# First full version of the chunked, hand-synchronised kernel: two graph convolutions, four skip-LSTM levels, two residual layer norms and the split-adjacency convolution

A Trainium2 kernel in raw Bass, reviewed for correctness before it was run.

## The reference

~~~python
import numpy as np
import jax
import jax.numpy as jnp
def _softmax(x, axis=-1):
    return jax.nn.softmax(x, axis=axis)
def _gelu(x):
    return jax.nn.gelu(x, approximate=True)
def _silu(x):
    return jax.nn.silu(x)
def _sigmoid(x):
    return jax.nn.sigmoid(x)
def _layernorm(x, axis=-1, eps=1e-05):
    m = jnp.mean(x, axis=axis, keepdims=True)
    v = jnp.var(x, axis=axis, keepdims=True)
    return (x - m) / jnp.sqrt(v + eps)
def _scatter_add(tgt, idx, src, axis=0):
    return tgt.at[idx].add(src)
def _segment_sum(src, seg, n):
    return jax.ops.segment_sum(src, seg, n)
kernel_name = 'mk_adj_resnorm_d2_adj_r2_0a1044'
def setup_inputs(seed: int=0):
    np.random.seed(seed)
    _w = jnp.asarray
    def _rec_inputs():
        import jax
        import jax.numpy as jnp
        _gk = jax.random.key(seed)
        x = -0.000125 + 0.9999 * jax.random.normal(jax.random.fold_in(_gk, 1), (128, 128, 128), jnp.float32)
        _w = (1.0 + jnp.arange(128, dtype=jnp.float32)) ** (-0.5)
        _w = _w / _w.mean()
        _pij = jnp.clip(0.03125 * _w[:, None] * _w[None, :], 0.0, 1.0)
        _a = jax.random.uniform(jax.random.fold_in(_gk, 2), (128, 128)) < _pij
        _a = jnp.logical_or(_a, jnp.swapaxes(_a, -1, -2))
        _a = jnp.logical_or(_a, jnp.eye(128, dtype=bool))
        _af = _a.astype(jnp.float32)
        _af = _af * jax.random.uniform(jax.random.fold_in(_gk, 3), (128, 128), jnp.float32, 0.05, 0.000488281)
        adj = _af
        return (x, adj)
    x, adj = _rec_inputs()
    def _L0_gnn_setup():
        import jax, jax.numpy as jnp
        import numpy as np
        B, T, D, H = (64, 1024, 128, 128)
        MAX_SKIP = 4
        def _lstm_last(Wih, Whh, bih, bhh, xs):
            N, _, Hd = xs.shape
            bias = bih + bhh
            def step(carry, x_t):
                h, c = carry
                g = x_t @ Wih.T + h @ Whh.T + bias
                i, f, gg, o = jnp.split(g, 4, axis=-1)
                c = jax.nn.sigmoid(f) * c + jax.nn.sigmoid(i) * jnp.tanh(gg)
                h = jax.nn.sigmoid(o) * jnp.tanh(c)
                return ((h, c), None)
            init = (jnp.zeros((N, Hd), xs.dtype), jnp.zeros((N, Hd), xs.dtype))
            (h_last, _), _ = jax.lax.scan(step, init, jnp.swapaxes(xs, 0, 1))
            return h_last
        key = jax.random.key(seed)
        ks = jax.random.split(key, 8)
        s = 0.05
        x = jax.random.normal(ks[0], (B, T, D), jnp.float32)
        adj = jax.random.uniform(ks[1], (T, T), jnp.float32) / T
        Wg0 = jax.random.normal(ks[2], (D, H), jnp.float32) * s
        bg0 = jnp.zeros((H,), jnp.float32)
        Wg1 = jax.random.normal(ks[3], (H, H), jnp.float32) * s
        bg1 = jnp.zeros((H,), jnp.float32)
        Wih = jax.random.normal(ks[4], (MAX_SKIP, 4 * H, H), jnp.float32) * s
        Whh = jax.random.normal(ks[5], (MAX_SKIP, 4 * H, H), jnp.float32) * s
        bih = jax.random.normal(ks[6], (MAX_SKIP, 4 * H), jnp.float32) * s
        bhh = jax.random.normal(ks[7], (MAX_SKIP, 4 * H), jnp.float32) * s
        return dict(x=x, adj=adj, Wg0=Wg0, bg0=bg0, Wg1=Wg1, bg1=bg1, Wih=Wih, Whh=Whh, bih=bih, bhh=bhh)
    _L0_gnn_all = _L0_gnn_setup()
    _L0_gnn_in = {k: v for k, v in _L0_gnn_all.items() if k in ('Wg0', 'bg0', 'Wg1', 'bg1', 'Wih', 'Whh', 'bih', 'bhh')}
    del _L0_gnn_all
    def _L1_gnn_setup():
        import jax, jax.numpy as jnp
        import numpy as np
        B, J, F_IN, F_OUT = (8192, 17, 128, 128)
        key = jax.random.key(seed)
        k1, k2, k3, k4 = jax.random.split(key, 4)
        gain = 1.414
        bound = gain * np.sqrt(6.0 / (F_IN + F_OUT))
        W = jax.random.uniform(k2, (3, F_IN, F_OUT), dtype=jnp.float32, minval=-bound, maxval=bound)
        stdv = 1.0 / np.sqrt(F_OUT)
        bias = jax.random.uniform(k4, (F_OUT,), dtype=jnp.float32, minval=-stdv, maxval=stdv)
        return {'x': jax.random.normal(k1, (B, J, F_IN), dtype=jnp.float32), 'W': W, 'adj': jax.random.uniform(k3, (J, J), dtype=jnp.float32), 'bias': bias}
    _L1_gnn_all = _L1_gnn_setup()
    _L1_gnn_in = {k: v for k, v in _L1_gnn_all.items() if k in ('W', 'bias')}
    del _L1_gnn_all
    return {'x': x, 'adj': adj, 'L0_gnn_Wg0': _L0_gnn_in['Wg0'], 'L0_gnn_bg0': _L0_gnn_in['bg0'], 'L0_gnn_Wg1': _L0_gnn_in['Wg1'], 'L0_gnn_bg1': _L0_gnn_in['bg1'], 'L0_gnn_Wih': _L0_gnn_in['Wih'], 'L0_gnn_Whh': _L0_gnn_in['Whh'], 'L0_gnn_bih': _L0_gnn_in['bih'], 'L0_gnn_bhh': _L0_gnn_in['bhh'], 'L1_gnn_W': _L1_gnn_in['W'], 'L1_gnn_bias': _L1_gnn_in['bias']}
def reference(x, adj, L0_gnn_Wg0, L0_gnn_bg0, L0_gnn_Wg1, L0_gnn_bg1, L0_gnn_Wih, L0_gnn_Whh, L0_gnn_bih, L0_gnn_bhh, L1_gnn_W, L1_gnn_bias):
    import jax
    import jax.numpy as jnp
    def _L0_gnn_ref(x, adj, Wg0, bg0, Wg1, bg1, Wih, Whh, bih, bhh):
        import jax, jax.numpy as jnp
        import numpy as np
        B, T, D, H = (64, 1024, 128, 128)
        MAX_SKIP = 4
        def _lstm_last(Wih, Whh, bih, bhh, xs):
            N, _, Hd = xs.shape
            bias = bih + bhh
            def step(carry, x_t):
                h, c = carry
                g = x_t @ Wih.T + h @ Whh.T + bias
                i, f, gg, o = jnp.split(g, 4, axis=-1)
                c = jax.nn.sigmoid(f) * c + jax.nn.sigmoid(i) * jnp.tanh(gg)
                h = jax.nn.sigmoid(o) * jnp.tanh(c)
                return ((h, c), None)
            init = (jnp.zeros((N, Hd), xs.dtype), jnp.zeros((N, Hd), xs.dtype))
            (h_last, _), _ = jax.lax.scan(step, init, jnp.swapaxes(xs, 0, 1))
            return h_last
        h = jax.nn.relu(jnp.einsum('ts,bsh->bth', adj, x @ Wg0 + bg0))
        h = jax.nn.relu(jnp.einsum('ts,bsh->bth', adj, h @ Wg1 + bg1))
        Bv, Tv, Hd = h.shape
        for p in range(1, MAX_SKIP + 1):
            nw = Tv // p
            wins = h[:, :nw * p, :].reshape(Bv * nw, p, Hd)
            last = _lstm_last(Wih[p - 1], Whh[p - 1], bih[p - 1], bhh[p - 1], wins)
            idx = jnp.arange(nw) * p + (p - 1)
            h = h.at[:, idx, :].set(last.reshape(Bv, nw, Hd))
        return h
    def _L1_gnn_ref(x, W, adj, bias):
        import jax, jax.numpy as jnp
        import numpy as np
        B, J, F_IN, F_OUT = (8192, 17, 128, 128)
        adj_0 = jnp.diag(jnp.diagonal(adj))
        adj_1 = jnp.triu(adj, k=1)
        adj_2 = jnp.tril(adj, k=-1)
        h = jnp.einsum('bjf,kfo->kbjo', x, W)
        out = jnp.einsum('ij,bjo->bio', adj_0, h[0]) + jnp.einsum('ij,bjo->bio', adj_1, h[1]) + jnp.einsum('ij,bjo->bio', adj_2, h[2])
        return out + bias[None, None, :]
    x = _layernorm(x + _L0_gnn_ref(x, adj, L0_gnn_Wg0, L0_gnn_bg0, L0_gnn_Wg1, L0_gnn_bg1, L0_gnn_Wih, L0_gnn_Whh, L0_gnn_bih, L0_gnn_bhh), axis=-1)
    x = _layernorm(x + _L1_gnn_ref(x, L1_gnn_W, adj, L1_gnn_bias), axis=-1)
    return x
_drawn_inputs = setup_inputs
def setup_inputs(seed=0):
    import zlib
    import numpy as np
    out = dict(_drawn_inputs(seed))
    spreads = {'L0_gnn_bg0': (0.0, 0.8), 'L0_gnn_bg1': (0.0, 0.8)}
    factors = {'L0_gnn_Wg0': 8.0,
     'L0_gnn_Wg1': 8.0,
     'L0_gnn_Wih': 8.0,
     'L0_gnn_Whh': 8.0,
     'L0_gnn_bih': 2.76,
     'L0_gnn_bhh': 2.811}
    for name, (base, spread) in spreads.items():
        noise = np.random.default_rng([zlib.crc32(name.encode()), seed]).standard_normal(out[name].shape)
        drawn = base * np.exp(spread * noise) if base else spread * noise
        out[name] = jnp.asarray(drawn.astype(out[name].dtype))
    for name, factor in factors.items():
        out[name] = (out[name] * factor).astype(out[name].dtype)
    return out
~~~

## The kernel

A first version; none has passed the check yet.

The batch is cut into eight chunks of 16. A five-segment software pipeline runs the LSTM levels of one chunk beside the graph convolution of the next chunk and the norms and second layer of the previous one. Every engine walks the same stage list, and each wait value comes from a running table of increments. PSUM is used as two halves of four banks, handed back and forth slot by slot. LSTM levels 2 to 4 use fp16 high and low pairs with weights scaled by 64, so that fast matmuls keep nearly fp32 accuracy.

~~~python
import concourse.bass as bass
from concourse import mybir
from contextlib import ExitStack
B, T, D = 128, 128, 128
LEVELS = 4
CB = 16
CHUNKS = B // CB
CT = CB * T
STREAMS = 2
SB = CB // STREAMS
BANK = 512
WSCALE = 64.0
EPS = 1e-5
GI, GF, GG, GO = range(4)
def steps(p, s, stream):
    return [("L", p, s, stream, part) for part in range(SB * T // BANK if p == 1 else 1)]
def gate_list(stage):
    return (GG, GI, GO) if stage[2] == 0 else (GG, GI, GF, GO)
def body(gcn, post):
    def g(name):
        return [(name,)] if gcn else []
    def q(*name):
        return [name] if post else []
    def l(p, s, a):
        return steps(p, s, a)
    return (g("loadx") + q("T", 0) + l(1, 0, 0) + q("T", 1) + [("loadr",)] + l(1, 0, 1) + q("norm1")
            + g("gZ") + l(2, 0, 0) + g("gH1") + l(2, 0, 1) + l(2, 1, 0) + g("gY") + l(2, 1, 1) + g("gH2")
            + l(3, 0, 0) + q("K", 0) + l(3, 0, 1) + l(3, 1, 0) + q("K", 1) + l(3, 1, 1)
            + l(3, 2, 0) + q("K", 2) + l(3, 2, 1) + l(4, 0, 0) + q("K", 3) + l(4, 0, 1)
            + l(4, 1, 0) + q("O", 0) + l(4, 1, 1) + l(4, 2, 0) + q("O", 1) + l(4, 2, 1)
            + l(4, 3, 0) + q("norm2") + l(4, 3, 1))
PROLOGUE = [("loadx",), ("gZ",), ("gH1",), ("gY",), ("gH2",)]
EPILOGUE = [("T", 0), ("T", 1), ("norm1",), ("K", 0), ("K", 1), ("K", 2), ("K", 3), ("O", 0), ("O", 1),
            ("norm2",)]
NO_PSUM = ("loadx", "loadr", "norm1", "norm2")
ADDS = {
    "loadx": {"xg_loaded": 16},
    "loadr": {"xr_loaded": 16},
    "gZ": {"for_act": 1, "z_ready": 1},
    "gH1": {"for_dve": 1, "h1_ready": 1},
    "gY": {"for_dve": 1, "y_ready": 1},
    "gH2": {"for_act": 1, "h2_ready": 1},
    "T": {"for_dve": 1, "u_ready": 1},
    "K": {"for_act": 1, "zk_ready": 1},
    "O": {"for_dve": 1, "v_ready": 1},
    "norm1": {"var_ready": 1, "rstd_ready": 1, "xn_ready": 1, "r_ready": 1, "dve_order": 7},
    "norm2": {"var_ready": 1, "rstd_ready": 1, "out_ready": 1, "stored": 16, "dve_order": 7},
}
READ_BY = {"gZ": "z_ready", "gH1": "h1_ready", "gY": "y_ready", "gH2": "h2_ready", "T": "u_ready",
           "K": "zk_ready", "O": "v_ready", "L": "acts"}
def adds(stage):
    if stage[0] != "L":
        return ADDS[stage[0]]
    n = len(gate_list(stage))
    return {"gates": n, "acts": n, "c_ready": 1, "tanhc": 1, "h_done": 1, "dve_order": 4 if stage[2] else 2}
NAMES = sorted({n for a in ADDS.values() for n in a} | set(adds(("L", 1, 1, 0, 0))))
class Segment:
    def __init__(self, stages, turns, chunk, before):
        self.stages, self.turns, self.chunk = stages, turns, chunk
        self.start = before.end() if before else dict.fromkeys(NAMES, 0)
        self.before = before
        self.through = []
        now = dict(self.start)
        for stage in stages:
            for name, n in adds(stage).items():
                now[name] += n
            self.through.append(dict(now))
        self.per_turn = {n: now[n] - self.start[n] for n in NAMES}
        self.slots = [k for k, s in enumerate(stages) if s[0] not in NO_PSUM]
        assert len(self.slots) % 2 == 0
    def end(self):
        return {n: self.start[n] + self.turns * self.per_turn[n] for n in NAMES}
    def half(self, k):
        return self.slots.index(k) % 2
def make_segments():
    segs = [Segment(PROLOGUE, 1, 0, None)]
    segs.append(Segment(body(True, False), 1, 0, segs[-1]))
    segs.append(Segment(body(True, True), CHUNKS - 2, 1, segs[-1]))
    segs.append(Segment(body(False, True), 1, CHUNKS - 1, segs[-1]))
    segs.append(Segment(EPILOGUE, 1, CHUNKS, segs[-1]))
    return segs
def build(nc, x, adj_t, w_ih, w_hh, b_ih, b_hh, wg0, bg0, wg1, bg1, w_l1, b_l1, out):
    fp32, fp16 = mybir.dt.float32, mybir.dt.float16
    ALU, ACT = mybir.AluOpType, mybir.ActivationFunctionType
    segments = make_segments()
    ctx = ExitStack()
    with ctx:
        def sb(name, shape, dt=fp32):
            return ctx.enter_context(nc.sbuf_tensor(name, shape, dt))
        def sem(name):
            return ctx.enter_context(nc.semaphore(name))
        adj_sb = sb("adj_sb", [T, T])
        adj3 = sb("adj3", [T, 3, T])
        wg0_sb = sb("wg0_sb", [D, D])
        wg1_sb = sb("wg1_sb", [D, D])
        wl1_sb = sb("wl1_sb", [D, 3, D])
        wih_sb = sb("wih_sb", [D, LEVELS, 4, D])
        whh_sb = sb("whh_sb", [D, LEVELS - 1, 4, D])
        wih_hi = sb("wih_hi", [D, LEVELS - 1, 4, D], fp16)
        wih_lo = sb("wih_lo", [D, LEVELS - 1, 4, D], fp16)
        whh_hi = sb("whh_hi", [D, LEVELS - 1, 4, D], fp16)
        whh_lo = sb("whh_lo", [D, LEVELS - 1, 4, D], fp16)
        bih_sb = sb("bih_sb", [D, LEVELS, 4])
        bhh_sb = sb("bhh_sb", [D, LEVELS, 4])
        gate_bias = sb("gate_bias", [D, LEVELS, 4])
        bg0_rows = sb("bg0_rows", [T, D])
        bg1_rows = sb("bg1_rows", [T, D])
        bl1_rows = sb("bl1_rows", [T, D])
        bias1 = sb("bias1", [D, T])
        neg_bias1 = sb("neg_bias1", [D, T])
        bias2 = sb("bias2", [T, D])
        ident = sb("ident", [D, D], fp16)
        minus_half = sb("minus_half", [T, CB])
        xg = sb("xg", [T, CB, D])
        xr = sb("xr", [T, CB, D])
        z = sb("z", [D, CB, T])
        h1 = sb("h1", [D, CB, T])
        y = sb("y", [T, CB, D])
        h2 = sb("h2", [D, CB, T])
        h_hi = sb("h_hi", [D, CB, T], fp16)
        h_lo = sb("h_lo", [D, CB, T], fp16)
        u = sb("u", [T, CB, D])
        xn = sb("xn", [T, CB, D])
        r = sb("r", [T, CB, D])
        zk = sb("zk", [D, CB, 3, T])
        v = sb("v", [T, CB, D])
        stats = sb("stats", [T, CB, 6])
        mean = sb("mean", [T, CB])
        diff = sb("diff", [T, CB])
        var = sb("var", [T, CB])
        rstd = sb("rstd", [T, CB])
        gate = [[sb(f"gate{n}_{g}", [D, BANK]) for g in range(4)] for n in range(2)]
        tanh_c = [sb(f"tanh_c{n}", [D, BANK]) for n in range(2)]
        h_new = [sb(f"h_new{n}", [D, BANK]) for n in range(2)]
        cell = [sb(f"cell{a}", [D, BANK]) for a in range(STREAMS)]
        prev_hi = [sb(f"prev_hi{a}", [D, BANK], fp16) for a in range(STREAMS)]
        prev_lo = [sb(f"prev_lo{a}", [D, BANK], fp16) for a in range(STREAMS)]
        ps = ctx.enter_context(nc.psum_tensor("ps", [128, 2, 4, BANK], fp32))
        S = {name: sem(name) for name in NAMES}
        w_loaded = sem("w_loaded")
        masks_made = sem("masks_made")
        split_done = sem("split_done")
        bias_ps = sem("bias_ps")
        bias_made = sem("bias_made")
        WLOADS = 13
        def value(seg, n, name, k=None):
            at = seg.start[name] if k is None else seg.through[k][name]
            return at if n is None else n * seg.per_turn[name] + at
        def find(seg, k, *stage):
            at = seg.stages.index(stage)
            assert at < k
            return at
        def walk(eng, run):
            for seg in segments:
                if seg.turns == 1:
                    for k, stage in enumerate(seg.stages):
                        run(seg, None, k, stage)
                else:
                    with eng.Fori(0, seg.turns) as n:
                        for k, stage in enumerate(seg.stages):
                            run(seg, n, k, stage)
        def lstm_index(seg, k):
            return sum(s[0] == "L" for s in seg.stages[:k])
        def windows(stage):
            return SB * (T // stage[1]) if stage[1] > 1 else BANK
        def positions(arr, stage):
            _, p, s, stream, part = stage
            if p == 1:
                b0 = stream * SB + part * (BANK // T)
                return arr[:, b0:b0 + BANK // T, :]
            n = T // p
            part_of = arr[:, stream * SB:(stream + 1) * SB, 0:n * p]
            return part_of.rearrange("h b (w s) -> h b w s", s=p)[:, :, :, s]
        def shaped(ap, stage):
            return ap[:, 0:windows(stage)].rearrange("h (b w) -> h b w", w=T // stage[1])
        block = ctx.enter_context(nc.Block())
        @block.sync
        def _(sp):
            for dst, src in ((adj_sb[:, :], adj_t), (wg0_sb[:, :], wg0), (bg0_rows[:, :], bg0),
                             (wg1_sb[:, :], wg1), (bg1_rows[:, :], bg1)):
                sp.dma_start(dst, src).then_inc(w_loaded, 16)
            def run(seg, n, k, stage):
                chunk = seg.chunk if n is None else n + seg.chunk
                if stage == ("loadx",):
                    ahead = 0 if seg is segments[0] else 1
                    if ahead:
                        sp.wait_ge(S["z_ready"], value(seg, n, "z_ready"))
                    sp.dma_start(xg[:, :, :], x[:, bass.ds((chunk + ahead) * CB, CB), :]
                                 ).then_inc(S["xg_loaded"], 16)
                elif stage == ("loadr",):
                    if seg.chunk:
                        sp.wait_ge(S["u_ready"], value(seg, n, "u_ready", k))
                    sp.dma_start(xr[:, :, :], x[:, bass.ds(chunk * CB, CB), :]).then_inc(S["xr_loaded"], 16)
                elif stage == ("norm2",):
                    sp.wait_ge(S["out_ready"], value(seg, n, "out_ready", k))
                    sp.dma_start(out[:, bass.ds((chunk - 1) * CB, CB), :], v[:, :, :]
                                 ).then_inc(S["stored"], 16)
            first = segments[0]
            run(first, None, 0, first.stages[0])
            for dst, src in ((wih_sb[:, :, :, :], w_ih), (bih_sb[:, :, :], b_ih), (bhh_sb[:, :, :], b_hh),
                             (whh_sb[:, :, :, :], w_hh), (wl1_sb[:, :, :], w_l1), (bl1_rows[:, :], b_l1)):
                sp.dma_start(dst, src).then_inc(w_loaded, 16)
            for seg in segments[1:]:
                if seg.turns == 1:
                    for k, stage in enumerate(seg.stages):
                        run(seg, None, k, stage)
                else:
                    with sp.Fori(0, seg.turns) as n:
                        for k, stage in enumerate(seg.stages):
                            run(seg, n, k, stage)
            sp.wait_ge(S["stored"], segments[-1].end()["stored"])
        FIRST_LOADS, ALL_LOADS = 5 * 16, 11 * 16
        @block.gpsimd
        def _(pool):
            nc.gpsimd.memset(ident[:, :], 0.0).then_inc(masks_made, 1)
            nc.gpsimd.memset(minus_half[:, :], -0.5).then_inc(masks_made, 1)
            pool.wait_ge(masks_made, 1)
            nc.gpsimd.affine_select(out=ident[:, :], in_=ident[:, :], compare_op=ALU.not_equal, fill=1.0,
                                    base=0, pattern=[[-1, D]], channel_multiplier=1).then_inc(masks_made, 1)
            pool.wait_ge(w_loaded, FIRST_LOADS)
            for part, (op, sign) in enumerate(((ALU.is_equal, 1), (ALU.is_gt, 1), (ALU.is_gt, -1))):
                nc.gpsimd.affine_select(out=adj3[:, part, :], in_=adj_sb[:, :], compare_op=op, fill=0.0,
                                        base=0, pattern=[[-sign, T]],
                                        channel_multiplier=sign).then_inc(masks_made, 1)
            pool.wait_ge(w_loaded, ALL_LOADS)
            def run(seg, n, k, stage):
                if stage in (("norm1",), ("norm2",)):
                    pool.wait_ge(S["var_ready"], value(seg, n, "var_ready", k))
                    nc.gpsimd.tensor_tensor(out=rstd[:, :], in0=var[:, :], in1=minus_half[:, :],
                                            op=ALU.pow).then_inc(S["rstd_ready"], 1)
                if stage == ("norm1",):
                    pool.wait_ge(S["xn_ready"], value(seg, n, "xn_ready", k))
                    nc.gpsimd.tensor_tensor(out=r[:, :, :], in0=xn[:, :, :],
                                            in1=bl1_rows[:, :].unsqueeze(1).broadcast_to([T, CB, D]),
                                            op=ALU.add).then_inc(S["r_ready"], 1)
            pool.wait_ge(masks_made, 6)
            walk(pool, run)
        @block.scalar
        def _(act):
            def run(seg, n, k, stage):
                kind = stage[0]
                if kind in ("gZ", "gH2", "K"):
                    act.wait_ge(S["for_act"], value(seg, n, "for_act", k))
                    half = seg.half(k)
                if kind == "gZ":
                    nc.scalar.activation(z[:, :, :], ps[:, half, :, :].rearrange("d q (b t) -> d (q b) t", t=T),
                                         ACT.Copy).then_inc(S["z_ready"], 1)
                elif kind == "gH2":
                    nc.scalar.activation(h2[:, :, :], ps[:, half, :, :].rearrange("d q (b t) -> d (q b) t", t=T),
                                         ACT.Relu).then_inc(S["h2_ready"], 1)
                elif kind == "K":
                    b0 = 4 * stage[1]
                    nc.scalar.activation(zk[:, b0:b0 + 4, :, :].rearrange("d b k t -> d b (k t)"),
                                         ps[:, half, :, 0:3 * T], ACT.Copy).then_inc(S["zk_ready"], 1)
                elif kind == "L":
                    _, p, s, stream, part = stage
                    unit, half, w = lstm_index(seg, k) % 2, seg.half(k), windows(stage)
                    gates = gate_list(stage)
                    before = value(seg, n, "h_done", k)
                    if not (seg.start["h_done"] == 0 and lstm_index(seg, k) < 2):
                        act.wait_ge(S["h_done"], before - 2)
                    ready = value(seg, n, "gates", k)
                    for j, g in enumerate(gates):
                        act.wait_ge(S["gates"], ready - len(gates) + 1 + j)
                        nc.scalar.activation(gate[unit][g][:, 0:w], ps[:, half, g, 0:w],
                                             ACT.Tanh if g == GG else ACT.Sigmoid,
                                             bias=gate_bias[:, p - 1, g:g + 1],
                                             scale=1.0 if p == 1 else 1.0 / WSCALE).then_inc(S["acts"], 1)
                    act.wait_ge(S["c_ready"], value(seg, n, "c_ready", k))
                    nc.scalar.activation(tanh_c[unit][:, 0:w], cell[stream][:, 0:w],
                                         ACT.Tanh).then_inc(S["tanhc"], 1)
            act.wait_ge(split_done, 6)
            walk(act, run)
        @block.vector
        def _(dve):
            dve.wait_ge(bias_ps, 1)
            nc.vector.tensor_copy(bias1[:, :], ps[:, 0, 0, 0:T]).then_inc(bias_made, 1)
            nc.vector.tensor_scalar(neg_bias1[:, :], ps[:, 0, 0, 0:T], -1.0, None, ALU.mult).then_inc(bias_made, 1)
            dve.wait_ge(bias_ps, 2)
            nc.vector.tensor_tensor(out=bias2[:, :], in0=ps[:, 1, 0, 0:D], in1=bg1_rows[:, :],
                                    op=ALU.add).then_inc(bias_made, 1)
            dve.wait_ge(bias_made, 3)
            dve.wait_ge(w_loaded, ALL_LOADS)
            nc.vector.tensor_tensor(out=gate_bias[:, :, :], in0=bih_sb[:, :, :], in1=bhh_sb[:, :, :],
                                    op=ALU.add).then_inc(split_done, 1)
            for level in range(LEVELS - 1):
                pass
            pairs = ((wih_sb[:, 1:LEVELS, :, :], wih_hi, wih_lo), (whh_sb[:, :, :, :], whh_hi, whh_lo))
            flat = "k p g n -> k (p g n)"
            for w, hi, lo in pairs:
                nc.vector.tensor_scalar(hi[:, :, :, :].rearrange(flat), w.rearrange(flat), WSCALE, None,
                                        ALU.mult).then_inc(split_done, 1)
            dve.wait_ge(split_done, 3)
            for w, hi, lo in pairs:
                nc.vector.scalar_tensor_tensor(out=lo[:, :, :, :].rearrange(flat), in0=w.rearrange(flat),
                                               scalar=WSCALE, in1=hi[:, :, :, :].rearrange(flat),
                                               op0=ALU.mult, op1=ALU.subtract).then_inc(split_done, 1)
            dve.wait_ge(split_done, 5)
            nc.vector.memset(mean[:, :], 0.0).then_inc(split_done, 1)
            dve.wait_ge(split_done, 6)
            def normalise(seg, n, k, src, dst, done):
                base = value(seg, n, "dve_order", k) - 7
                count = [0]
                def link(ins, wait=True):
                    count[0] += 1
                    ins.then_inc(S["dve_order"], 1)
                    if wait:
                        dve.wait_ge(S["dve_order"], base + count[0])
                for b in range(CB):
                    last = nc.vector.bn_stats(stats[:, b, :], src[:, b, :])
                link(last)
                even, odd = stats[:, :, 1], stats[:, :, 4]
                link(nc.vector.tensor_tensor(out=diff[:, :], in0=even, in1=odd, op=ALU.subtract), False)
                link(nc.vector.tensor_tensor(out=mean[:, :], in0=even, in1=odd, op=ALU.add), False)
                link(nc.vector.tensor_tensor(out=var[:, :], in0=stats[:, :, 2], in1=stats[:, :, 5], op=ALU.add))
                link(nc.vector.tensor_tensor(out=diff[:, :], in0=diff[:, :], in1=diff[:, :], op=ALU.mult), False)
                link(nc.vector.tensor_scalar(var[:, :], var[:, :], 1.0 / D, EPS, ALU.mult, ALU.add), False)
                link(nc.vector.tensor_scalar(mean[:, :], mean[:, :], 0.5, None, ALU.mult))
                nc.vector.scalar_tensor_tensor(out=var[:, :], in0=diff[:, :], scalar=0.25, in1=var[:, :],
                                               op0=ALU.mult, op1=ALU.add).then_inc(S["var_ready"], 1)
                dve.wait_ge(S["rstd_ready"], value(seg, n, "rstd_ready", k))
                for b in range(CB):
                    last = nc.vector.tensor_scalar(dst[:, b, :], src[:, b, :], mean[:, b:b + 1], rstd[:, b:b + 1],
                                                   ALU.subtract, ALU.mult)
                last.then_inc(S[done], 1)
            def run(seg, n, k, stage):
                kind = stage[0]
                if kind in ("gH1", "gY", "T", "O"):
                    dve.wait_ge(S["for_dve"], value(seg, n, "for_dve", k))
                    half = seg.half(k)
                    whole = ps[:, half, :, :].rearrange("d q (b t) -> d (q b) t", t=T)
                if kind == "gH1":
                    nc.vector.tensor_tensor(out=h1[:, :, :], in0=whole,
                                            in1=neg_bias1[:, :].unsqueeze(1).broadcast_to([D, CB, T]),
                                            op=ALU.max).then_inc(S["h1_ready"], 1)
                elif kind == "gY":
                    nc.vector.tensor_tensor(out=y[:, :, :], in0=whole,
                                            in1=bias2[:, :].unsqueeze(1).broadcast_to([T, CB, D]),
                                            op=ALU.add).then_inc(S["y_ready"], 1)
                elif kind == "T":
                    b0 = stage[1] * SB
                    dve.wait_ge(S["xr_loaded"], value(seg, n, "xr_loaded"))
                    nc.vector.tensor_tensor(out=u[:, b0:b0 + SB, :], in0=whole[:, 0:SB, :],
                                            in1=xr[:, b0:b0 + SB, :], op=ALU.add).then_inc(S["u_ready"], 1)
                elif kind == "norm1":
                    dve.wait_ge(S["u_ready"], value(seg, n, "u_ready", k))
                    normalise(seg, n, k, u, xn, "xn_ready")
                elif kind == "O":
                    b0 = stage[1] * SB
                    dve.wait_ge(S["r_ready"], value(seg, n, "r_ready", k))
                    if seg.start["out_ready"] or n is not None:
                        dve.wait_ge(S["stored"], value(seg, n, "stored"))
                    nc.vector.tensor_tensor(out=v[:, b0:b0 + SB, :], in0=whole[:, 0:SB, :],
                                            in1=r[:, b0:b0 + SB, :], op=ALU.add).then_inc(S["v_ready"], 1)
                elif kind == "norm2":
                    dve.wait_ge(S["v_ready"], value(seg, n, "v_ready", k))
                    normalise(seg, n, k, v, v, "out_ready")
                elif kind == "L":
                    _, p, s, stream, part = stage
                    unit, w = lstm_index(seg, k) % 2, windows(stage)
                    gates = gate_list(stage)
                    g_ = [t[:, 0:w] for t in gate[unit]]
                    c, tc, h = cell[stream][:, 0:w], tanh_c[unit][:, 0:w], h_new[unit][:, 0:w]
                    acts = value(seg, n, "acts", k)
                    order = value(seg, n, "dve_order", k)
                    dve.wait_ge(S["acts"], acts - len(gates) + 2)
                    if s == 0:
                        nc.vector.tensor_tensor(out=c, in0=g_[GI], in1=g_[GG], op=ALU.mult).then_inc(S["c_ready"], 1)
                    else:
                        nc.vector.tensor_tensor(out=g_[GG], in0=g_[GI], in1=g_[GG],
                                                op=ALU.mult).then_inc(S["dve_order"], 1)
                        dve.wait_ge(S["acts"], acts - 1)
                        nc.vector.tensor_tensor(out=c, in0=g_[GF], in1=c, op=ALU.mult).then_inc(S["dve_order"], 1)
                        dve.wait_ge(S["dve_order"], order - 2)
                        nc.vector.tensor_tensor(out=c, in0=c, in1=g_[GG], op=ALU.add).then_inc(S["c_ready"], 1)
                    last_step = s == p - 1
                    if last_step:
                        hi, lo = positions(h_hi, stage), positions(h_lo, stage)
                    else:
                        hi, lo = shaped(prev_hi[stream], stage), shaped(prev_lo[stream], stage)
                    dve.wait_ge(S["acts"], acts)
                    dve.wait_ge(S["tanhc"], value(seg, n, "tanhc", k))
                    nc.vector.tensor_tensor(out=h, in0=g_[GO], in1=tc, op=ALU.mult).then_inc(S["dve_order"], 1)
                    dve.wait_ge(S["dve_order"], order - 1)
                    h = shaped(h_new[unit], stage)
                    nc.vector.tensor_copy(hi, h).then_inc(S["dve_order"], 1)
                    dve.wait_ge(S["dve_order"], order)
                    nc.vector.tensor_tensor(out=lo, in0=h, in1=hi, op=ALU.subtract).then_inc(S["h_done"], 1)
            walk(dve, run)
        @block.tensor
        def _(pe):
            pe.wait_ge(w_loaded, FIRST_LOADS)
            nc.tensor.matmul(ps[:, 0, 0, 0:T], bg0_rows[:, :], adj_sb[:, :], start=True, stop=True).then_inc(bias_ps, 1)
            pe.wait_ge(bias_made, 2)
            nc.tensor.matmul(ps[:, 1, 0, 0:D], bias1[:, :], wg1_sb[:, :], start=True, stop=True).then_inc(bias_ps, 1)
            pe.wait_ge(bias_made, 3)
            def free_half(seg, n, k):
                slot = seg.slots.index(k)
                if slot >= 2:
                    at = seg.slots[slot - 2]
                    name = READ_BY[seg.stages[at][0]]
                    pe.wait_ge(S[name], value(seg, n, name, at))
                elif seg.before:
                    prior = seg.before
                    name = READ_BY[prior.stages[prior.slots[slot - 2]][0]]
                    back = value(seg, n, name)
                    later = sum(adds(prior.stages[at]).get(name, 0) for at in prior.slots[slot - 2:][1:])
                    pe.wait_ge(S[name], back - later)
            def run(seg, n, k, stage):
                kind = stage[0]
                if kind in NO_PSUM:
                    return
                half = seg.half(k)
                free_half(seg, n, k)
                whole = ps[:, half, :, :].rearrange("d q (b t) -> d (q b) t", t=T)
                if kind == "gZ":
                    pe.wait_ge(S["xg_loaded"], value(seg, n, "xg_loaded", k))
                    for b in range(CB):
                        last = nc.tensor.matmul(whole[:, b, :], xg[:, b, :], adj_sb[:, :], start=True, stop=True)
                    last.then_inc(S["for_act"], 1)
                elif kind == "gH1":
                    pe.wait_ge(S["z_ready"], value(seg, n, "z_ready", k))
                    for q in range(4):
                        last = nc.tensor.matmul(ps[:, half, q, :], wg0_sb[:, :], z[:, 4 * q:4 * q + 4, :],
                                                start=True, stop=True)
                    last.then_inc(S["for_dve"], 1)
                elif kind == "gY":
                    pe.wait_ge(S["h1_ready"], value(seg, n, "h1_ready", k))
                    for b in range(CB):
                        last = nc.tensor.matmul(whole[:, b, :], h1[:, b, :], wg1_sb[:, :], start=True, stop=True)
                    last.then_inc(S["for_dve"], 1)
                elif kind == "gH2":
                    pe.wait_ge(S["y_ready"], value(seg, n, "y_ready", k))
                    for b in range(CB):
                        last = nc.tensor.matmul(whole[:, b, :], y[:, b, :], adj_sb[:, :], start=True, stop=True)
                    last.then_inc(S["for_act"], 1)
                elif kind == "T":
                    pe.wait_ge(S["h_done"], value(seg, n, "h_done") - (1 if stage[1] == 0 else 0))
                    for j in range(SB):
                        b = stage[1] * SB + j
                        nc.tensor.matmul(whole[:, j, :], h_hi[:, b, :], ident[:, :], start=True, stop=False)
                        last = nc.tensor.matmul(whole[:, j, :], h_lo[:, b, :], ident[:, :], start=False, stop=True)
                    last.then_inc(S["for_dve"], 1)
                elif kind == "K":
                    pe.wait_ge(S["xn_ready"], value(seg, n, "xn_ready", k))
                    for j in range(4):
                        last = nc.tensor.matmul(ps[:, half, j, 0:3 * T], xn[:, 4 * stage[1] + j, :],
                                                adj3[:, :, :].rearrange("s k t -> s (k t)"), start=True, stop=True)
                    last.then_inc(S["for_act"], 1)
                elif kind == "O":
                    b0 = stage[1] * SB
                    pe.wait_ge(S["zk_ready"], value(seg, n, "zk_ready", k) - (2 if stage[1] == 0 else 0))
                    for j in range(SB):
                        for part in range(3):
                            last = nc.tensor.matmul(whole[:, j, :], zk[:, b0 + j, part, :], wl1_sb[:, part, :],
                                                    start=part == 0, stop=part == 2)
                    last.then_inc(S["for_dve"], 1)
                elif kind == "L":
                    _, p, s, stream, part = stage
                    gates = gate_list(stage)
                    if p == 1:
                        pe.wait_ge(S["h2_ready"], value(seg, n, "h2_ready"))
                        for g in gates:
                            nc.tensor.matmul(ps[:, half, g, :], wih_sb[:, 0, g, :], positions(h2, stage),
                                             start=True, stop=True).then_inc(S["gates"], 1)
                        return
                    if s == 0:
                        before = [j for j in range(k) if seg.stages[j][0] == "L" and seg.stages[j][3] == stream][-1]
                        pe.wait_ge(S["h_done"], value(seg, n, "h_done", before))
                    x_hi, x_lo = positions(h_hi, stage), positions(h_lo, stage)
                    w_hi, w_lo = wih_hi[:, p - 2, :, :], wih_lo[:, p - 2, :, :]
                    for g in gates:
                        o = shaped(ps[:, half, g, :], stage)
                        nc.tensor.matmul(o, w_hi[:, g, :], x_hi, start=True, stop=False)
                        nc.tensor.matmul(o, w_hi[:, g, :], x_lo, start=False, stop=False)
                        last = nc.tensor.matmul(o, w_lo[:, g, :], x_hi, start=False, stop=s == 0)
                        if s == 0:
                            last.then_inc(S["gates"], 1)
                    if s > 0:
                        before = find(seg, k, "L", p, s - 1, stream, 0)
                        pe.wait_ge(S["h_done"], value(seg, n, "h_done", before))
                        x_hi, x_lo = shaped(prev_hi[stream], stage), shaped(prev_lo[stream], stage)
                        w_hi, w_lo = whh_hi[:, p - 2, :, :], whh_lo[:, p - 2, :, :]
                        for g in gates:
                            o = shaped(ps[:, half, g, :], stage)
                            nc.tensor.matmul(o, w_hi[:, g, :], x_hi, start=False, stop=False)
                            nc.tensor.matmul(o, w_hi[:, g, :], x_lo, start=False, stop=False)
                            nc.tensor.matmul(o, w_lo[:, g, :], x_hi, start=False,
                                             stop=True).then_inc(S["gates"], 1)
            pe.wait_ge(masks_made, 6)
            pe.wait_ge(split_done, 6)
            pe.wait_ge(w_loaded, ALL_LOADS)
            walk(pe, run)
def kernel(**inputs):
    import numpy as np
    import concourse.bacc as bacc
    from concourse.bass_utils import run_bass_kernel_spmd
    def f(a):
        return np.asarray(a)
    ih, hh = f(inputs["L0_gnn_Wih"]), f(inputs["L0_gnn_Whh"])
    rows = lambda a: np.broadcast_to(f(a)[None, :], (T, D))
    arrays = {
        "x": f(inputs["x"]).transpose(1, 0, 2),
        "adj_t": f(inputs["adj"]).T,
        "w_ih": ih.reshape(LEVELS, 4, D, D).transpose(3, 0, 1, 2),
        "w_hh": hh.reshape(LEVELS, 4, D, D)[1:].transpose(3, 0, 1, 2),
        "b_ih": f(inputs["L0_gnn_bih"]).reshape(LEVELS, 4, D).transpose(2, 0, 1),
        "b_hh": f(inputs["L0_gnn_bhh"]).reshape(LEVELS, 4, D).transpose(2, 0, 1),
        "wg0": f(inputs["L0_gnn_Wg0"]),
        "bg0": rows(inputs["L0_gnn_bg0"]),
        "wg1": f(inputs["L0_gnn_Wg1"]),
        "bg1": rows(inputs["L0_gnn_bg1"]),
        "w_l1": f(inputs["L1_gnn_W"]).transpose(1, 0, 2),
        "b_l1": rows(inputs["L1_gnn_bias"]),
    }
    nc = bacc.Bacc("TRN2", target_bir_lowering=False, num_devices=1)
    feeds, aps = {}, []
    for name, a in arrays.items():
        feeds[name] = np.ascontiguousarray(a)
        aps.append(nc.dram_tensor(name, a.shape, mybir.dt.float32, kind="ExternalInput").ap())
    out = nc.dram_tensor("out", (T, B, D), mybir.dt.float32, kind="ExternalOutput").ap()
    build(nc, *aps, out)
    got = run_bass_kernel_spmd(nc, [feeds], core_ids=[0]).results[0]["out"]
    return got.transpose(1, 0, 2)
~~~

## The check

The check is the build for the chip, then a run in the instruction-level simulator with its race detector on. The run must end, and the outputs must be finite and agree with the reference within bounds. The ways it can end:

A. it passes
B. a data race: two accesses to the same memory (SBUF, PSUM or DRAM) that nothing orders, a PSUM bank conflict among them
C. a semaphore race: a wait that different increments can meet, or an increment or clear that is not ordered with a wait and can change what the wait sees
D. deadlock or hang: instructions wait on each other for ever, whether the build finds the cycle, the simulator stops, or the run times out
E. NaN or inf turns up in an output or on the way
F. wrong values: finite, but they differ from the reference by more than the check allows
G. a read of memory that was never written or still holds another tile's data, or an access out of bounds
H. the build refuses the kernel: no space, an operand or instruction that the hardware rules do not allow, or a check of the builder such as low-precision accumulation
I. the chip stops the program with an error

## The review, before the run

**Start-up loads (least trusted).** SP issues five DMAs, then the first `xg` load, then six more DMAs with no wait between them. All eleven weight loads do `.then_inc(w_loaded, 16)`, so the total is 176.

PE does `pe.wait_ge(w_loaded, FIRST_LOADS)` and Pool does `pool.wait_ge(w_loaded, FIRST_LOADS)`, with 5*16 = 80. While they wait, up to 176 can arrive. Four early loads plus one late load reach 80. So do engine-by-engine increments of 1 taken from several loads.

The Trainium skill's page "DMA: Bandwidth & Descriptors" says a DMA's up to 16 engines finish independently, that completion is not FIFO per issuing engine, and that two in-flight DMAs sharing a semaphore can fill each other's count. A wait for 80 therefore does not prove that `adj_sb`, `bg0_rows` or `wg1_sb` have landed. The wait for `ALL_LOADS` (176) is sound, because it needs every increment. Only a checker that takes one queue's DMAs as ordered would accept the wait for 80.

**Other DMA semaphores.** Each has one transfer in flight.
- `xg_loaded`: the next load waits on `z_ready`, which follows gZ's read of `xg`.
- `xr_loaded`: the next load waits on `u_ready` through T1.
- `stored`: O waits for the turn-start value before rewriting `v`. The final wait is 8*16 = 128, matching six loop turns plus two single segments.

**Compute semaphores.** Each is incremented by one engine only.
- `gates` and `acts` add 3 for s=0 and 4 otherwise. The DVE wait `acts - len(gates) + 2` covers GG and GI, and `acts - 1` covers GF.
- `dve_order` adds 2 or 4 per LSTM stage and 7 per norm. The seven `link` calls match.
- `masks_made` reaches 6, `split_done` 6 and `bias_made` 3.

**PSUM halves.** Slot counts are 4, 26, 34, 30 and 8, all even, so parity holds across segments. `free_half` waits for the reader two slots back. At the loop edge the previous two slots are L(4,3,0) and L(4,3,1) both for the preceding segment and for the loop itself. For slot 0 the subtraction `later` is 4, which is right. Each gate has its own bank, and accumulation groups within one bank run one after another.

**SBUF reuse.**
- `gate` and `tanh_c` alternate by LSTM index (22 per body) and are guarded by `h_done` at `before - 2`.
- `prev_hi` and `h_hi` are rewritten only after `acts`, hence after PE has read them.
- `h_hi` read by T0 and T1 is protected because DVE takes `for_dve` before the level-1 write.
- `z`, `h1`, `y`, `h2` and `zk` are rewritten after a later PE increment.
- `xn` is protected on the Pool side by `r_ready`, which O waits for.
- Same-engine DVE read-after-write pairs all have a wait.

**Deadlock.** All engines follow one stage order. Every wait names an earlier stage or an earlier step of the same stage. T uses the turn-start `xr_loaded`, so `loadr` waiting on T1 makes no cycle.

**Space and shapes.** SBUF adds up to about 183 KB per partition, under the roughly 208 KiB usable; PSUM is exactly 16 KiB. Level widths are 512, 336 and 256 columns. The gH1 and level-1 matmuls pair a flat 512-column output with a `[D, 4, T]` moving operand. Element counts agree, but a strict builder could object.

**Numerics.** `max(x, -bias1)` with `bias2 = bias1ᵀ·Wg1 + bg1` reproduces relu plus bias. The transposed-adjacency masks are correct for diagonal, upper and lower. The combined variance uses 0.25·diff² for two halves of 64. Weights times 64 fit fp16 and the activation scale undoes the factor. Positions 126 and 127 stay untouched at level 3, as in the reference.

The steady state closes on paper. The partial wait on a semaphore shared by eleven in-flight DMAs does not.

Chances: A 33%, B 8%, C 41%, D 3%, E 1%, F 4%, G 2%, H 7%, I 1%.

Forecast: C

## The result

The version failed with a semaphore race.

~~~text
SemaphoreRace: PE (I-2488) waits for semaphore $123 w_loaded >= 80, which can be met by SP (I-52) (incremented it to 16), SP (I-53) (incremented it to 32), SP (I-54) (incremented it to 48), SP (I-55) (incremented it to 64), SP (I-56) (incremented it to 80) and also by SP (I-56) (incremented it to 80), SP (I-58) (incremented it to 96), SP (I-59) (incremented it to 112), SP (I-60) (incremented it to 128), SP (I-61) (incremented it to 144): on hardware the wait may pass after either.
~~~

## The repair

A later version passed the same check. Against the failing version:

~~~diff
--- before.py
+++ after.py
@@ -138,11 +138,11 @@
         ps = ctx.enter_context(nc.psum_tensor("ps", [128, 2, 4, BANK], fp32))
         S = {name: sem(name) for name in NAMES}
         w_loaded = sem("w_loaded")
+        more_loaded = sem("more_loaded")
         masks_made = sem("masks_made")
         split_done = sem("split_done")
         bias_ps = sem("bias_ps")
         bias_made = sem("bias_made")
-        WLOADS = 13
         def value(seg, n, name, k=None):
             at = seg.start[name] if k is None else seg.through[k][name]
             return at if n is None else n * seg.per_turn[name] + at
@@ -199,7 +199,7 @@
             run(first, None, 0, first.stages[0])
             for dst, src in ((wih_sb[:, :, :, :], w_ih), (bih_sb[:, :, :], b_ih), (bhh_sb[:, :, :], b_hh),
                              (whh_sb[:, :, :, :], w_hh), (wl1_sb[:, :, :], w_l1), (bl1_rows[:, :], b_l1)):
-                sp.dma_start(dst, src).then_inc(w_loaded, 16)
+                sp.dma_start(dst, src).then_inc(more_loaded, 16)
             for seg in segments[1:]:
                 if seg.turns == 1:
                     for k, stage in enumerate(seg.stages):
@@ -209,7 +209,7 @@
                         for k, stage in enumerate(seg.stages):
                             run(seg, n, k, stage)
             sp.wait_ge(S["stored"], segments[-1].end()["stored"])
-        FIRST_LOADS, ALL_LOADS = 5 * 16, 11 * 16
+        FIRST_LOADS, MORE_LOADS = 5 * 16, 6 * 16
         @block.gpsimd
         def _(pool):
             nc.gpsimd.memset(ident[:, :], 0.0).then_inc(masks_made, 1)
@@ -222,7 +222,7 @@
                 nc.gpsimd.affine_select(out=adj3[:, part, :], in_=adj_sb[:, :], compare_op=op, fill=0.0,
                                         base=0, pattern=[[-sign, T]],
                                         channel_multiplier=sign).then_inc(masks_made, 1)
-            pool.wait_ge(w_loaded, ALL_LOADS)
+            pool.wait_ge(more_loaded, MORE_LOADS)
             def run(seg, n, k, stage):
                 if stage in (("norm1",), ("norm2",)):
                     pool.wait_ge(S["var_ready"], value(seg, n, "var_ready", k))
@@ -280,11 +280,9 @@
             nc.vector.tensor_tensor(out=bias2[:, :], in0=ps[:, 1, 0, 0:D], in1=bg1_rows[:, :],
                                     op=ALU.add).then_inc(bias_made, 1)
             dve.wait_ge(bias_made, 3)
-            dve.wait_ge(w_loaded, ALL_LOADS)
+            dve.wait_ge(more_loaded, MORE_LOADS)
             nc.vector.tensor_tensor(out=gate_bias[:, :, :], in0=bih_sb[:, :, :], in1=bhh_sb[:, :, :],
                                     op=ALU.add).then_inc(split_done, 1)
-            for level in range(LEVELS - 1):
-                pass
             pairs = ((wih_sb[:, 1:LEVELS, :, :], wih_hi, wih_lo), (whh_sb[:, :, :, :], whh_hi, whh_lo))
             flat = "k p g n -> k (p g n)"
             for w, hi, lo in pairs:
@@ -489,7 +487,7 @@
                                              stop=True).then_inc(S["gates"], 1)
             pe.wait_ge(masks_made, 6)
             pe.wait_ge(split_done, 6)
-            pe.wait_ge(w_loaded, ALL_LOADS)
+            pe.wait_ge(more_loaded, MORE_LOADS)
             walk(pe, run)
 def kernel(**inputs):
     import numpy as np
~~~

## Which parts matter

Each of these was run through the same check:

- only the part of the repair at lines 141 to 141 (from `masks_made = sem("masks_made")`) of the failing version: failed with a semaphore race, as before
- only the part of the repair at lines 145 to 145 (from `WLOADS = 13`) of the failing version: failed with a semaphore race, as before
- the repair without its part at lines 145 to 145 (from `WLOADS = 13`) of the failing version: passed the check
- the repair without its part at lines 202 to 202 (from `sp.dma_start(dst, src).then_inc(w_loaded, 16)`) of the failing version: failed with a semaphore race, as before

## Why

The fault is in the start-up loads. SP issues five weight DMAs, then the `xg` load, then six more weight DMAs. No wait stands between them. All eleven weight loads increment one semaphore: the first five through `sp.dma_start(dst, src).then_inc(w_loaded, 16)`, and the six late ones through the identical line at 202.

`w_loaded` can therefore reach 11*16 = 176. PE's first wait is `pe.wait_ge(w_loaded, FIRST_LOADS)`, where `FIRST_LOADS` is 5*16 = 80. That wait is meant to say that `adj_sb`, `wg0_sb`, `bg0_rows`, `wg1_sb` and `bg1_rows` have landed. While PE waits, the late loads may already be adding to the count, so any five of the eleven completions make 80.

The tool's message lists two such sets. One is I-52 to I-56, which by issue order are the five early loads. The other is I-56 with I-58 to I-61, which is one early load and four late ones. The gap at I-57 fits the `xg` load, which increments `xg_loaded`. The totals "to 96" up to "to 144" are the program-order sums, 16 per load.

The message names PE only. Pool has the same wait for 80 before it reads `adj_sb` in `affine_select`, so by the code it has the same fault. The old waits for 176 were sound, because 176 needs every increment.

The repair adds `more_loaded = sem("more_loaded")` and changes the late loads to `.then_inc(more_loaded, 16)`. Now `w_loaded` can reach only 80 and `more_loaded` only 96. Every wait asks for the full total of its semaphore, so no other set of increments can meet it. This is a cure: the wait now proves that the five early loads have landed.

The runs show that the change at line 202 is needed. The repair without that change failed with a semaphore race again. The new semaphore alone at 141 also failed, since nothing used it. The three waits changed from `ALL_LOADS` to `MORE_LOADS`, and the constant itself, follow from the split: with 202 moved, `w_loaded` never reaches 176, so the old waits could not pass. None of those edits was run apart.

Ordering is kept. PE waits on both semaphores before its stage walk. DVE now waits on `more_loaded` only, and the early `bg1_rows` reaches it through `bias_ps`, which PE raises after its own wait for 80.

Removing `WLOADS = 13` has nothing to do with the fault: the repair without it passed. The deleted `for level in range(LEVELS - 1): pass` is an empty loop and cannot matter by the code (not run apart).

The evidence does not show why the tool chose that second set, nor the message of the variant that kept line 202. Having PE and Pool wait for all 176 at the start should also close the race, at the cost of overlap (not run).

## On a chip

It can do harm on a chip: the Trainium skill's page "DMA: Bandwidth & Descriptors" says a DMA's engines finish independently and that two in-flight DMAs on one semaphore can fill each other's count, with stale partitions observed in one test. Here 14 engines at five increments, one at six and one at four also sum to 80, with one engine's share of `bg1_rows` still missing; if that share were still missing when DVE forms `bias2`, a stale bias would serve every chunk. How often engines drift that far apart, with the `xg` load in between, is not shown, and nothing was run on a chip.

## The review in hindsight

The review forecast C and named the cause. The deciding step was to compare the wait with what the semaphore can reach: "While they wait, up to 176 can arrive. Four early loads plus one late load reach 80." It also separated the unsound wait for 80 from the sound one for 176, and it named Pool's wait as well as PE's.

It left a real doubt about the tool: "Only a checker that takes one queue's DMAs as ordered would accept the wait for 80." The result answers that. All the listed increments come from SP, and the checker still counted them as alternatives.

The 33% it gave to passing fits that doubt, though the review does not say what the figure rested on. Its finding that the rest closes is borne out: the later version changed only the load semaphores and dead lines, and it passed.

## What to carry to other kernels

When several DMAs in flight share a semaphore, a wait for less than the total of all increments that can arrive before it passes need not prove that a given load has landed. For each such wait, add up every increment that can arrive before it passes; if the sum exceeds the waited value, another set may meet it. Give each group of loads that is waited for separately its own semaphore, and move both the increments and the waits: declaring the new semaphore alone did not help here. Issue from one engine's queue does not order the increments of two DMAs in flight on one semaphore, for the checker or by the skill page.
